# Top-2 gated LoRA layer folded into a LoRA feed-forward with residual

A Trainium2 kernel in raw Bass, and a series of changes to it. Each change is traced through the code, then its result is given.

The kernel first adds the scaled feed-forward LoRA product to the feed-forward weight (`ft`, `add_ft`), then multiplies the result by nine blocks of the first layer's weights (`m_block`) to get one merged matrix in `m_hi` and `m_lo`. A loop over four tiles of 512 rows then computes logits and low-rank features, picks two experts, scales the features by their gates and writes bias, product and residual to the output. Each fp32 operand of the products is split into a high and a low float32r part: the scalar engine makes the high parts, and the vector engine and GPSIMD make the low parts. The tensor engine accumulates into eight PSUM banks, and `FT_BANK`, `C_BANK`, `T_BANK`, the bank arguments of `m_block`, `hi_m` and `lo_m` and the `ob % 4` of `features` and `ranks` say which bank each step uses. The sync engine issues all loads and stores, and explicit semaphores such as `ft_product`, `ft_added`, `m_product` and `bank_read` order the engines.

## The reference

~~~python
import numpy as np
import jax
import jax.numpy as jnp
def _softmax(x, axis=-1):
    return jax.nn.softmax(x, axis=axis)
def _gelu(x):
    return jax.nn.gelu(x, approximate=True)
def _silu(x):
    return jax.nn.silu(x)
def _sigmoid(x):
    return jax.nn.sigmoid(x)
def _layernorm(x, axis=-1, eps=1e-05):
    m = jnp.mean(x, axis=axis, keepdims=True)
    v = jnp.var(x, axis=axis, keepdims=True)
    return (x - m) / jnp.sqrt(v + eps)
def _scatter_add(tgt, idx, src, axis=0):
    return tgt.at[idx].add(src)
def _segment_sum(src, seg, n):
    return jax.ops.segment_sum(src, seg, n)
kernel_name = 'mk_adaln_ffn_d1_seqx_r4_2dda2a'
def setup_inputs(seed: int=0):
    np.random.seed(seed)
    _w = jnp.asarray
    def _rec_inputs():
        import jax
        import jax.numpy as jnp
        _rk = jax.random.key(seed)
        x = -0.000125 + 0.9999 * jax.random.normal(jax.random.fold_in(_rk, 1), (32, 64, 1024), jnp.float32)
        _lenS = 64 - jax.random.randint(jax.random.fold_in(_rk, 7), (32,), 0, max(1, 64 // 4) + 1, jnp.int32)
        _lenS2 = 64 - jax.random.randint(jax.random.fold_in(_rk, 8), (32,), 0, max(1, 64 // 4) + 1, jnp.int32)
        itok_B_0_7 = jax.random.randint(jax.random.fold_in(_rk, 11), (32,), 0, 8, jnp.int32)
        return (x, itok_B_0_7)
    x, itok_B_0_7 = _rec_inputs()
    def _L0_cond_setup():
        import jax, jax.numpy as jnp
        import numpy as np
        TOP_K = 2
        LANG_BIAS = 5.0
        SCALING = 32.0 / 16.0
        LANGUAGE_PAD_ID = -1
        key = jax.random.key(seed)
        ks = jax.random.split(key, 6)
        B, T, D, O, E, R = (4, 512, 1024, 1024, 8, 16)
        x = jax.random.normal(ks[0], (B, T, D), dtype=jnp.float32)
        language_ids = jax.random.randint(ks[1], (B,), 0, E).astype(jnp.int64)
        W = jax.random.normal(ks[2], (O, D), dtype=jnp.float32) * (1.0 / np.sqrt(D))
        Wr = jax.random.normal(ks[3], (E, D), dtype=jnp.float32) * (1.0 / np.sqrt(D))
        A = jax.random.normal(ks[4], (E, R, D), dtype=jnp.float32) * (1.0 / np.sqrt(D))
        Bm = jax.random.normal(ks[5], (O, R), dtype=jnp.float32) * 0.0
        Bm = jnp.broadcast_to(Bm, (E, O, R)) + jax.random.normal(ks[5], (E, O, R), dtype=jnp.float32) * 0.02
        return {'x': x, 'language_ids': language_ids, 'W': W, 'Wr': Wr, 'A': A, 'B': Bm}
    _L0_cond_all = _L0_cond_setup()
    _L0_cond_in = {k: v for k, v in _L0_cond_all.items() if k in ('W', 'Wr', 'A', 'B')}
    del _L0_cond_all
    def _L0_ffn_setup():
        import jax, jax.numpy as jnp
        import numpy as np
        B_, S, D_IN, D_OUT = (4, 512, 1024, 1024)
        N, RANK, ALPHA = (8, 16, 32)
        SCALE = ALPHA / RANK
        key = jax.random.key(seed)
        kx, ka, kb, kw, kbias = jax.random.split(key, 5)
        x = jax.random.normal(kx, (B_, S, D_IN), dtype=jnp.float32)
        lora_A = jax.random.normal(ka, (N, RANK, D_IN), dtype=jnp.float32) * (1.0 / np.sqrt(D_IN))
        lora_B = jax.random.normal(kb, (N, D_OUT, RANK), dtype=jnp.float32) * (1.0 / np.sqrt(RANK))
        W = jax.random.normal(kw, (D_OUT, D_IN), dtype=jnp.float32) * (1.0 / np.sqrt(D_IN))
        bias = jax.random.normal(kbias, (D_OUT,), dtype=jnp.float32) * 0.01
        lora_weights = jnp.full((N,), 1.0 / N, dtype=jnp.float32)
        return {'x': x, 'lora_A': lora_A, 'lora_B': lora_B, 'W': W, 'bias': bias, 'lora_weights': lora_weights}
    _L0_ffn_all = _L0_ffn_setup()
    _L0_ffn_in = {k: v for k, v in _L0_ffn_all.items() if k in ('lora_A', 'lora_B', 'W', 'bias', 'lora_weights')}
    del _L0_ffn_all
    return {'x': x, 'itok_B_0_7': itok_B_0_7, 'L0_cond_W': _L0_cond_in['W'], 'L0_cond_Wr': _L0_cond_in['Wr'], 'L0_cond_A': _L0_cond_in['A'], 'L0_cond_B': _L0_cond_in['B'], 'L0_ffn_lora_A': _L0_ffn_in['lora_A'], 'L0_ffn_lora_B': _L0_ffn_in['lora_B'], 'L0_ffn_W': _L0_ffn_in['W'], 'L0_ffn_bias': _L0_ffn_in['bias'], 'L0_ffn_lora_weights': _L0_ffn_in['lora_weights']}
def reference(x, itok_B_0_7, L0_cond_W, L0_cond_Wr, L0_cond_A, L0_cond_B, L0_ffn_lora_A, L0_ffn_lora_B, L0_ffn_W, L0_ffn_bias, L0_ffn_lora_weights):
    import jax
    import jax.numpy as jnp
    def _L0_cond_ref(x, language_ids, W, Wr, A, B):
        import jax, jax.numpy as jnp
        import numpy as np
        TOP_K = 2
        LANG_BIAS = 5.0
        SCALING = 32.0 / 16.0
        LANGUAGE_PAD_ID = -1
        base = jnp.einsum('btd,od->bto', x, W)
        E = Wr.shape[0]
        logits = jnp.einsum('btd,ed->bte', x.astype(jnp.float32), Wr.astype(jnp.float32))
        expert_targets = language_ids
        valid = expert_targets >= 0
        tgt = jnp.where(valid, expert_targets, 0)
        bias = jax.nn.one_hot(tgt, E, dtype=logits.dtype) * LANG_BIAS
        bias = jnp.where(valid[:, None], bias, 0.0)
        logits = logits + bias[:, None, :]
        topw, topi = jax.lax.top_k(logits, TOP_K)
        weights = jax.nn.softmax(topw, axis=-1)
        gates = jnp.sum(jax.nn.one_hot(topi, E, dtype=weights.dtype) * weights[..., None], axis=-2)
        gates = gates.astype(x.dtype)
        h = jnp.einsum('btd,erd->bter', x, A)
        lora_out = jnp.einsum('bter,bte,eor->bto', h, gates, B)
        return base + SCALING * lora_out
    def _L0_ffn_ref(x, lora_A, lora_B, W, bias, lora_weights):
        import jax, jax.numpy as jnp
        import numpy as np
        B_, S, D_IN, D_OUT = (4, 512, 1024, 1024)
        N, RANK, ALPHA = (8, 16, 32)
        SCALE = ALPHA / RANK
        h = jnp.einsum('bsd,nrd->nbsr', x, lora_A)
        coef = (SCALE * lora_weights)[:, None, None]
        lora_out = jnp.einsum('nbsr,nor->bso', h, lora_B * coef)
        base = jnp.einsum('bsd,od->bso', x, W) + bias
        return base + lora_out
    x = x + _L0_ffn_ref(_L0_cond_ref(x, itok_B_0_7, L0_cond_W, L0_cond_Wr, L0_cond_A, L0_cond_B), L0_ffn_lora_A, L0_ffn_lora_B, L0_ffn_W, L0_ffn_bias, L0_ffn_lora_weights)
    return x
_drawn_inputs = setup_inputs
def setup_inputs(seed=0):
    import zlib
    import numpy as np
    out = dict(_drawn_inputs(seed))
    spreads = {'L0_ffn_lora_weights': (0.125, 0.2)}
    factors = {'L0_cond_Wr': 4.778, 'L0_ffn_bias': 8.0}
    for name, (base, spread) in spreads.items():
        noise = np.random.default_rng([zlib.crc32(name.encode()), seed]).standard_normal(out[name].shape)
        drawn = base * np.exp(spread * noise) if base else spread * noise
        out[name] = jnp.asarray(drawn.astype(out[name].dtype))
    for name, factor in factors.items():
        out[name] = (out[name] * factor).astype(out[name].dtype)
    return out
~~~

## The kernel

This version passes the check below.

~~~python
import concourse.bass as bass
from concourse import mybir
from contextlib import ExitStack
ROWS, D = 2048, 1024
P = 128
KD = D // P
E, R = 8, 16
ER = E * R
HALF = 512
NH = D // HALF
TILE = 512
TILES = ROWS // TILE
SUBS = TILE // P
SEQ = 64
KM = KD + 1
GROUP = 3
GROUPS = KM // GROUP
HR = ER + E
LANG_BIAS = 5.0
SCALING = 2.0
BELOW = -3.0e38
RAW = 4
STAGES = 4
M_BANKS = 6
C_BANK = [6, 7, 4, 5]
T_BANK = 6
FT_BANK = [4, 5, 6, 7, 1, 2, 3, 4] + [4 + (n - 7) % 4 for n in range(8, 16)]
WARM_UP = 9
PIECES = [("F00", 0), ("W0", 1), ("F01", 2), ("F02", 3), ("F03", 0), ("W1", 1), ("W2", 2),
          ("F10", 3), ("F11", 0), ("F12", 1), ("F13", 2), ("A", 3)]
X_SLOT = [3, 0, 1, 2]
def adaln_ffn(nc, x, ids, w_blocks, wr, a, lora_a, lora_b, ffn_w, bias, lora_weights, out):
    f32, f32r, i32 = mybir.dt.float32, mybir.dt.float32r, mybir.dt.int32
    ALU = mybir.AluOpType
    ACT = mybir.ActivationFunctionType
    AX = mybir.AxisListType
    slot_of, loaded = {}, {}
    fills = [0] * RAW
    for name, slot in PIECES:
        fills[slot] += 1
        slot_of[name], loaded[name] = slot, 16 * fills[slot]
    FILLS_X = [fills[s] + (GROUPS - 1) * (s < GROUP) for s in X_SLOT]
    M_BLOCKS = KM * NH
    ctx = ExitStack()
    with ctx:
        def sb(name, shape, dt=f32):
            return ctx.enter_context(nc.sbuf_tensor(name, shape, dt))
        def sem(name):
            return ctx.enter_context(nc.semaphore(name))
        raw = sb("raw", [P, RAW, 1024])
        m_hi = sb("m_hi", [P, KM, D], f32r)
        m_lo = sb("m_lo", [P, KM, D], f32r)
        fx_hi = sb("fx_hi", [P, 2, KD, 512], f32r)
        fx_lo = sb("fx_lo", [P, 2, KD, 512], f32r)
        w_hi = sb("w_hi", [P, GROUP, KD, P], f32r)
        w_lo = sb("w_lo", [P, GROUP, KD, P], f32r)
        aw = sb("aw", [P, KD, 2 * HR], f32r)
        wr_raw = sb("wr_raw", [P, KD, E])
        g_hi = sb("g_hi", [P, TILE], f32r)
        g_lo = sb("g_lo", [P, TILE], f32r)
        stage = sb("stage", [P, STAGES, TILE])
        h_part = sb("h_part", [P, SUBS, HR])
        hl = sb("hl", [P, SUBS, HR])
        gh = sb("gh", [P, SUBS, ER])
        ident = sb("ident", [P, P])
        coef = sb("coef", [P, 1])
        bias_col = sb("bias_col", [P, KD])
        ids_raw = sb("ids_raw", [P, ROWS // P], i32)
        ids_rank = sb("ids_rank", [P, ROWS // P])
        rank = sb("rank", [P, ROWS // P, E])
        lang = sb("lang", [P, ROWS // P, E])
        logits = sb("logits", [P, SUBS, E])
        rest = sb("rest", [P, SUBS, E])
        hit = sb("hit", [P, 2, SUBS, E])
        score = sb("score", [P, 2, SUBS, E])
        best = sb("best", [P, 2, SUBS])
        top = sb("top", [P, 2, SUBS])
        first = sb("first", [P, SUBS, E])
        second = sb("second", [P, SUBS, E])
        gap = sb("gap", [P, SUBS])
        expo = sb("expo", [P, SUBS])
        denom = sb("denom", [P, SUBS])
        inv = sb("inv", [P, SUBS])
        weight = sb("weight", [P, 2, SUBS])
        part = sb("part", [P, 2, SUBS, E])
        gates = sb("gates", [P, SUBS, E])
        ps = ctx.enter_context(nc.psum_tensor("ps", [P, 8, 512], f32))
        af_hi, af_lo = m_hi[:, KM - 1, :], m_lo[:, KM - 1, :]
        bf_hi, bf_lo = m_hi[:, KM - 2, :], m_lo[:, KM - 2, :]
        AF_STAGE, BF_STAGE = [0, 2], [1, 3]
        halves = [slice(h * HALF, (h + 1) * HALF) for h in range(NH)]
        raw_loaded = [sem(f"raw_loaded{s}") for s in range(RAW)]
        af_loaded = [sem(f"af_loaded{h}") for h in range(NH)]
        bf_loaded = [sem(f"bf_loaded{h}") for h in range(NH)]
        coef_loaded = sem("coef_loaded")
        wr_loaded = sem("wr_loaded")
        ids_loaded = sem("ids_loaded")
        bias_loaded = sem("bias_loaded")
        af_hi_done, af_lo_done = sem("af_hi_done"), sem("af_lo_done")
        bf_hi_done, bf_lo_done = sem("bf_hi_done"), sem("bf_lo_done")
        ft_hi_done = sem("ft_hi_done")
        ft0_even_lo = sem("ft0_even_lo")
        ft0_odd_lo = sem("ft0_odd_lo")
        ft1_lo = sem("ft1_lo")
        w_hi_done, w_lo_done = sem("w_hi_done"), sem("w_lo_done")
        w0_front_lo = sem("w0_front_lo")
        aw_hi_done, aw_lo_done = sem("aw_hi_done"), sem("aw_lo_done")
        x_hi_done, x_lo_done = sem("x_hi_done"), sem("x_lo_done")
        ft_product = sem("ft_product")
        ft_added = sem("ft_added")
        m_product = sem("m_product")
        m_hi_done = sem("m_hi_done")
        bank_read = sem("bank_read")
        ident_zero = sem("ident_zero")
        ident_ready = sem("ident_ready")
        rank_ready = sem("rank_ready")
        ids_ready = sem("ids_ready")
        lang_hit = sem("lang_hit")
        lang_ready = sem("lang_ready")
        h_product = sem("h_product")
        h_part_read = sem("h_part_read")
        hl_ready = sem("hl_ready")
        logits_ready = sem("logits_ready")
        top_ready = [sem(f"top_ready{i}") for i in range(2)]
        hit_ready = [sem(f"hit_ready{i}") for i in range(2)]
        score_ready = [sem(f"score_ready{i}") for i in range(2)]
        best_ready = [sem(f"best_ready{i}") for i in range(2)]
        chosen = [sem(f"chosen{i}") for i in range(2)]
        rest_ready = sem("rest_ready")
        gap_ready = sem("gap_ready")
        expo_ready = sem("expo_ready")
        denom_ready = sem("denom_ready")
        inv_ready = sem("inv_ready")
        weight_ready = [sem(f"weight_ready{i}") for i in range(2)]
        part_ready = sem("part_ready")
        gates_ready = sem("gates_ready")
        gh_ready = sem("gh_ready")
        g_turned = sem("g_turned")
        g_hi_done = sem("g_hi_done")
        g_lo_done = sem("g_lo_done")
        out_product = sem("out_product")
        x_staged = sem("x_staged")
        stage_free = [sem(f"stage_free{s}") for s in range(STAGES)]
        block = ctx.enter_context(nc.Block())
        @block.sync
        def _(sp):
            dram = {"A": a} | {f"W{d}": w_blocks[d] for d in range(GROUP)}
            dram |= {f"F{h}{q}": ffn_w[h, q] for h in range(NH) for q in range(KD // 2)}
            def load_low_rank(h):
                sp.dma_start(stage[:, AF_STAGE[h], :], lora_a[:, halves[h]]).then_inc(af_loaded[h], 16)
                if h == 0:
                    sp.dma_start(coef[:, :], lora_weights.rearrange("(e a) -> e a", a=1)
                                 .unsqueeze(1).to_broadcast([E, R, 1])).then_inc(coef_loaded, 16)
                sp.dma_start(stage[:, BF_STAGE[h], :], lora_b[:, halves[h]]).then_inc(bf_loaded[h], 16)
            ended = {"F03": [(ft0_even_lo, 1), (ft0_odd_lo, 1)], "W1": [(w_lo_done, 1), (w0_front_lo, 1)],
                     "W2": [(ft0_even_lo, 2), (ft0_odd_lo, 2)], "F10": [(ft0_even_lo, 3), (ft0_odd_lo, 3)],
                     "F11": [(ft0_even_lo, 4), (ft0_odd_lo, 4)], "F12": [(w_lo_done, 2)], "F13": [(w_lo_done, 3)],
                     "A": [(ft1_lo, 2)]}
            load_low_rank(0)
            for name, slot in PIECES:
                for s, count in ended.get(name, []):
                    sp.wait_ge(s, count)
                sp.dma_start(raw[:, slot, :], dram[name]).then_inc(raw_loaded[slot], 16)
                if name == "F00":
                    load_low_rank(1)
            sp.dma_start(wr_raw[:, :, :], wr).then_inc(wr_loaded, 16)
            for b in range(P // SEQ):
                sp.dma_start(ids_raw[SEQ * b:SEQ * (b + 1), :], ids[b, :].partition_broadcast(SEQ))\
                  .then_inc(ids_loaded, 16)
            sp.dma_start(bias_col[:, :], bias).then_inc(bias_loaded, 16)
            for d in range(GROUP, KM):
                if d < 2 * GROUP:
                    sp.wait_ge(ft1_lo, 2 * (d - GROUP) + 4)
                else:
                    sp.wait_ge(w_lo_done, d - GROUP + 1)
                sp.dma_start(raw[:, d % GROUP, :], w_blocks[d]).then_inc(raw_loaded[d % GROUP], 16)
            def load_x(t, used):
                for i in range(4):
                    sp.wait_ge(*used(i))
                    sp.dma_start(raw[:, X_SLOT[i], :], x[bass.ds(4 * t + i, 1), :, :]
                                 .rearrange("a p n -> (a p) n")).then_inc(raw_loaded[X_SLOT[i]], 16)
            def store(t):
                for ob in range(KD):
                    sp.wait_ge(bank_read, M_BLOCKS + KD * t + ob + 1)
                    sp.dma_start(out[bass.ds(KD * t + ob, 1), :, :].rearrange("a p n -> (a p) n"),
                                 stage[:, ob % STAGES, :]).then_inc(stage_free[ob % STAGES], 16)
            load_x(0, lambda i: (aw_lo_done, 2) if i == 0 else (w_lo_done, KM - GROUP + i))
            with sp.Fori(0, TILES - 1) as t:
                load_x(t + 1, lambda i: (x_lo_done, 4 * t + i + 1))
                store(t)
            store(TILES - 1)
            for s in range(STAGES):
                sp.wait_ge(stage_free[s], 16 + 16 * TILES * KD // STAGES)
        @block.scalar
        def _(act):
            def hi_af(h):
                act.wait_ge(af_loaded[h], 16)
                nc.scalar.activation(af_hi[:, halves[h]], stage[:, AF_STAGE[h], :], ACT.Copy).then_inc(af_hi_done, 1)
            def hi_bf(h):
                act.wait_ge(coef_loaded, 16)
                act.wait_ge(bf_loaded[h], 16)
                nc.scalar.activation(bf_hi[:, halves[h]], stage[:, BF_STAGE[h], :], ACT.Copy, scale=coef[:, 0:1])\
                  .then_inc(bf_hi_done, 1)
            def hi_ft(h, *chunks):
                for c in chunks:
                    half = halves[c % 2]
                    act.wait_ge(ft_added, KD * h + c + 1)
                    nc.scalar.activation(fx_hi[:, h, c, :], raw[:, slot_of[f"F{h}{c // 2}"], half],
                                         ACT.Copy).then_inc(ft_hi_done, 1)
            def hi_w(j, count):
                act.wait_ge(raw_loaded[slot_of[f"W{j}"] if isinstance(count, str) else j],
                            loaded[count] if isinstance(count, str) else count)
                nc.scalar.activation(w_hi[:, j, :, :].rearrange("p c n -> p (c n)"),
                                     raw[:, slot_of[f"W{j}"] if isinstance(count, str) else j, :],
                                     ACT.Copy).then_inc(w_hi_done, 1)
            def hi_m(n, d, h, b):
                act.wait_ge(m_product, n + 1)
                nc.scalar.activation(m_hi[:, bass.ds(d, 1), h * HALF:(h + 1) * HALF].rearrange("p a n -> p (a n)"),
                                     ps[:, b, :], ACT.Copy).then_inc(m_hi_done, 1)
            def hi_x(t, i, parity):
                act.wait_ge(raw_loaded[X_SLOT[i]], 16 * FILLS_X[i] + 16 * (t + 1))
                dst = fx_hi[:, bass.ds(parity, 1), 2 * i:2 * i + 2, :].rearrange("p a c n -> p (a c n)")
                nc.scalar.activation(dst, raw[:, X_SLOT[i], :], ACT.Copy).then_inc(x_hi_done, 1)
            hi_af(0)
            hi_bf(0)
            hi_af(1)
            hi_ft(0, 0, 1)
            hi_bf(1)
            hi_w(0, "W0")
            hi_ft(0, 2, 3, 4, 5, 6, 7)
            hi_w(1, "W1")
            hi_w(2, "W2")
            hi_m(0, 0, 0, 0)
            hi_ft(1, 0, 1, 2, 3)
            hi_m(1, 1, 0, 1)
            hi_ft(1, 4, 5, 6, 7)
            hi_m(2, 2, 0, 2)
            act.wait_ge(raw_loaded[slot_of["A"]], loaded["A"])
            nc.scalar.activation(aw[:, :, 0:ER], raw[:, slot_of["A"], :].rearrange("p (c n) -> p c n", c=KD),
                                 ACT.Copy).then_inc(aw_hi_done, 1)
            act.wait_ge(wr_loaded, 16)
            nc.scalar.activation(aw[:, :, ER:HR], wr_raw[:, :, :], ACT.Copy).then_inc(aw_hi_done, 1)
            with act.Fori(1, GROUPS) as g:
                for j in range(GROUP):
                    hi_m(2 * GROUP * g - GROUP + j, GROUP * (g - 1) + j, 1, GROUP + j)
                    hi_w(j, 16 * fills[j] + 16 * g)
                for j in range(GROUP):
                    hi_m(2 * GROUP * g + j, GROUP * g + j, 0, j)
            for j in range(GROUP):
                for i in ((0, 1), (2,), (3,))[j]:
                    hi_x(0, i, 0)
                hi_m(M_BLOCKS - GROUP + j, KM - GROUP + j, 1, GROUP + j)
            def window(t):
                for s in range(SUBS):
                    act.wait_ge(h_product, SUBS * t + s + 1)
                    nc.scalar.activation(h_part[:, s, :], ps[:, C_BANK[s], HR:2 * HR], ACT.Copy)\
                      .then_inc(h_part_read, 1)
                act.wait_ge(gap_ready, t + 1)
                nc.scalar.activation(expo[:, :], gap[:, :], ACT.Exp).then_inc(expo_ready, 1)
                act.wait_ge(g_turned, t + 1)
                nc.scalar.activation(g_hi[:, :], ps[:, T_BANK, :], ACT.Copy).then_inc(g_hi_done, 1)
            with act.Fori(0, TILES - 1) as t:
                window(t)
                for i in range(4):
                    hi_x(t + 1, i, (t + 1) % 2)
            window(TILES - 1)
        @block.gpsimd
        def _(pool):
            def lo(dst, src, hi, hi_ready, count, done):
                pool.wait_ge(hi_ready, count)
                nc.gpsimd.tensor_tensor(dst, src, hi.bitcast(f32), ALU.subtract).then_inc(done, 1)
            def lo_ft(h, c, done):
                lo(fx_lo[:, h, c, :], raw[:, slot_of[f"F{h}{c // 2}"], halves[c % 2]], fx_hi[:, h, c, :],
                   ft_hi_done, KD * h + c + 1, done)
            def lo_w(j, slot, count, start=0):
                lo(w_lo[:, j, start:, :].rearrange("p c n -> p (c n)"), raw[:, slot, start * P:],
                   w_hi[:, j, start:, :].rearrange("p c n -> p (c n)"), w_hi_done, count, w_lo_done)
            for s in range(STAGES):
                pool.sem_inc(stage_free[s], 16)
            nc.gpsimd.memset(ident[:, :], 0.0).then_inc(ident_zero, 1)
            pool.wait_ge(ident_zero, 1)
            nc.gpsimd.affine_select(out=ident[:, :], in_=ident[:, :], compare_op=ALU.not_equal, fill=1.0,
                                    base=0, pattern=[[-1, P]], channel_multiplier=1).then_inc(ident_ready, 1)
            lo_ft(0, 0, ft0_even_lo)
            lo_w(0, slot_of["W0"], 1, start=KD // 2)
            for c in (2, 4, 6):
                lo_ft(0, c, ft0_even_lo)
            lo_w(1, slot_of["W1"], 2)
            lo_w(2, slot_of["W2"], 3)
            for c in range(KD):
                lo_ft(1, c, ft1_lo)
            lo(aw[:, :, HR:HR + ER], raw[:, slot_of["A"], :].rearrange("p (c n) -> p c n", c=KD), aw[:, :, 0:ER],
               aw_hi_done, 1, aw_lo_done)
            lo(aw[:, :, HR + ER:2 * HR], wr_raw[:, :, :], aw[:, :, ER:HR], aw_hi_done, 2, aw_lo_done)
            with pool.Fori(1, GROUPS) as g:
                for j in range(GROUP):
                    lo_w(j, j, GROUP * g + j + 1)
            with pool.Fori(0, TILES // 2) as pair:
                for par in range(2):
                    t = 2 * pair + par
                    for i in range(4):
                        lo(fx_lo[:, par, 2 * i:2 * i + 2, :].rearrange("p c n -> p (c n)"), raw[:, X_SLOT[i], :],
                           fx_hi[:, par, 2 * i:2 * i + 2, :].rearrange("p c n -> p (c n)"),
                           x_hi_done, 4 * t + i + 1, x_lo_done)
                    pool.wait_ge(x_lo_done, 4 * t + 4)
                    for ob in range(KD):
                        pool.wait_ge(stage_free[ob % STAGES], 16 * (KD // STAGES) * t + 16 * (ob // STAGES + 1))
                        nc.gpsimd.tensor_tensor(stage[:, ob % STAGES, :], fx_hi[:, par, ob, :].bitcast(f32),
                                                fx_lo[:, par, ob, :].bitcast(f32), ALU.add).then_inc(x_staged, 1)
        @block.vector
        def _(dve):
            mult, add, eq = ALU.mult, ALU.add, ALU.is_equal
            def lo_af(h):
                dve.wait_ge(af_hi_done, h + 1)
                nc.vector.tensor_tensor(af_lo[:, halves[h]], stage[:, AF_STAGE[h], :],
                                        af_hi[:, halves[h]].bitcast(f32), ALU.subtract).then_inc(af_lo_done, 1)
            def lo_bf(h):
                dve.wait_ge(bf_hi_done, h + 1)
                nc.vector.scalar_tensor_tensor(out=bf_lo[:, halves[h]], in0=stage[:, BF_STAGE[h], :],
                                               scalar=coef[:, 0:1], in1=bf_hi[:, halves[h]].bitcast(f32),
                                               op0=mult, op1=ALU.subtract).then_inc(bf_lo_done, 1)
            def add_ft(h, *chunks):
                for c in chunks:
                    piece = f"F{h}{c // 2}"
                    half = raw[:, slot_of[piece], halves[c % 2]]
                    dve.wait_ge(raw_loaded[slot_of[piece]], loaded[piece])
                    dve.wait_ge(ft_product, KD * h + c + 1)
                    nc.vector.scalar_tensor_tensor(out=half, in0=ps[:, FT_BANK[KD * h + c], :], scalar=SCALING,
                                                   in1=half, op0=mult, op1=add).then_inc(ft_added, 1)
            def lo_ft0(c):
                dve.wait_ge(ft_hi_done, c + 1)
                nc.vector.tensor_tensor(fx_lo[:, 0, c, :], raw[:, slot_of[f"F0{c // 2}"], halves[c % 2]],
                                        fx_hi[:, 0, c, :].bitcast(f32), ALU.subtract).then_inc(ft0_odd_lo, 1)
            def lo_m(n, d, h, b):
                cols = m_hi[:, bass.ds(d, 1), h * HALF:(h + 1) * HALF].rearrange("p a n -> p (a n)")
                dst = m_lo[:, bass.ds(d, 1), h * HALF:(h + 1) * HALF].rearrange("p a n -> p (a n)")
                dve.wait_ge(m_hi_done, n + 1)
                nc.vector.tensor_tensor(dst, ps[:, b, :], cols.bitcast(f32), ALU.subtract).then_inc(bank_read, 1)
            lo_af(0)
            lo_bf(0)
            add_ft(0, 0, 1)
            lo_af(1)
            lo_ft0(1)
            lo_bf(1)
            front = w_hi[:, 0, 0:KD // 2, :].rearrange("p c n -> p (c n)")
            dve.wait_ge(w_hi_done, 1)
            nc.vector.tensor_tensor(w_lo[:, 0, 0:KD // 2, :].rearrange("p c n -> p (c n)"),
                                    raw[:, slot_of["W0"], 0:KD // 2 * P], front.bitcast(f32), ALU.subtract)\
              .then_inc(w0_front_lo, 1)
            add_ft(0, 2, 3, 4)
            lo_ft0(3)
            add_ft(0, 5, 6)
            lo_ft0(5)
            add_ft(0, 7)
            lo_ft0(7)
            lo_m(0, 0, 0, 0)
            add_ft(1, 0, 1, 2, 3)
            lo_m(1, 1, 0, 1)
            add_ft(1, 4, 5, 6, 7)
            lo_m(2, 2, 0, 2)
            for e in range(E):
                ins = nc.vector.memset(rank[:, :, e:e + 1], float(E - e))
            ins.then_inc(rank_ready, 1)
            dve.wait_ge(ids_loaded, 16 * P // SEQ)
            nc.vector.tensor_scalar(ids_rank[:, :], ids_raw[:, :], -1.0, float(E), mult, add).then_inc(ids_ready, 1)
            dve.wait_ge(rank_ready, 1)
            dve.wait_ge(ids_ready, 1)
            nc.vector.tensor_tensor(lang[:, :, :], rank[:, :, :],
                                    ids_rank[:, :].unsqueeze(2).to_broadcast([P, ROWS // P, E]), eq)\
              .then_inc(lang_hit, 1)
            dve.wait_ge(lang_hit, 1)
            nc.vector.tensor_scalar(lang[:, :, :], lang[:, :, :], LANG_BIAS, None, mult).then_inc(lang_ready, 1)
            with dve.Fori(1, GROUPS) as g:
                for j in range(GROUP):
                    lo_m(2 * GROUP * g - GROUP + j, GROUP * (g - 1) + j, 1, GROUP + j)
                for j in range(GROUP):
                    lo_m(2 * GROUP * g + j, GROUP * g + j, 0, j)
            for j in range(GROUP):
                lo_m(M_BLOCKS - GROUP + j, KM - GROUP + j, 1, GROUP + j)
            dve.wait_ge(lang_ready, 1)
            dve.wait_ge(bias_loaded, 16)
            def spread(v):
                return v.unsqueeze(2).to_broadcast([P, SUBS, E])
            def choose(t, i, src):
                nc.vector.tensor_reduce(top[:, i, :], src[:, :, :], AX.X, ALU.max).then_inc(top_ready[i], 1)
                dve.wait_ge(top_ready[i], t + 1)
                nc.vector.tensor_tensor(hit[:, i, :, :], src[:, :, :], spread(top[:, i, :]), eq)\
                  .then_inc(hit_ready[i], 1)
                dve.wait_ge(hit_ready[i], t + 1)
                nc.vector.tensor_tensor(score[:, i, :, :], hit[:, i, :, :], rank[:, 0:SUBS, :], mult)\
                  .then_inc(score_ready[i], 1)
                dve.wait_ge(score_ready[i], t + 1)
                nc.vector.tensor_reduce(best[:, i, :], score[:, i, :, :], AX.X, ALU.max).then_inc(best_ready[i], 1)
                dve.wait_ge(best_ready[i], t + 1)
                nc.vector.tensor_tensor((first, second)[i][:, :, :], score[:, i, :, :], spread(best[:, i, :]), eq)\
                  .then_inc(chosen[i], 1)
                dve.wait_ge(chosen[i], t + 1)
            def window(t):
                for s in range(SUBS):
                    dve.wait_ge(h_part_read, SUBS * t + s + 1)
                    nc.vector.tensor_tensor(hl[:, s, :], ps[:, C_BANK[s], 0:HR], h_part[:, s, :], add)\
                      .then_inc(hl_ready, 1)
                dve.wait_ge(hl_ready, SUBS * t + SUBS)
                nc.vector.tensor_tensor(logits[:, :, :], hl[:, :, ER:HR], lang[:, bass.ds(SUBS * t, SUBS), :], add)\
                  .then_inc(logits_ready, 1)
                dve.wait_ge(logits_ready, t + 1)
                choose(t, 0, logits)
                nc.vector.scalar_tensor_tensor(out=rest[:, :, :], in0=first[:, :, :], scalar=BELOW,
                                               in1=logits[:, :, :], op0=mult, op1=add).then_inc(rest_ready, 1)
                dve.wait_ge(rest_ready, t + 1)
                choose(t, 1, rest)
                nc.vector.tensor_tensor(gap[:, :], top[:, 1, :], top[:, 0, :], ALU.subtract).then_inc(gap_ready, 1)
                dve.wait_ge(expo_ready, t + 1)
                nc.vector.tensor_scalar(denom[:, :], expo[:, :], 1.0, None, add).then_inc(denom_ready, 1)
                dve.wait_ge(denom_ready, t + 1)
                nc.vector.reciprocal(inv[:, :], denom[:, :]).then_inc(inv_ready, 1)
                dve.wait_ge(inv_ready, t + 1)
                nc.vector.tensor_scalar(weight[:, 0, :], inv[:, :], SCALING, None, mult).then_inc(weight_ready[0], 1)
                dve.wait_ge(weight_ready[0], t + 1)
                nc.vector.tensor_tensor(weight[:, 1, :], expo[:, :], weight[:, 0, :], mult)\
                  .then_inc(weight_ready[1], 1)
                dve.wait_ge(weight_ready[1], t + 1)
                for i in range(2):
                    ins = nc.vector.tensor_tensor(part[:, i, :, :], (first, second)[i][:, :, :],
                                                  spread(weight[:, i, :]), mult)
                ins.then_inc(part_ready, 1)
                dve.wait_ge(part_ready, t + 1)
                nc.vector.tensor_tensor(gates[:, :, :], part[:, 0, :, :], part[:, 1, :, :], add)\
                  .then_inc(gates_ready, 1)
                dve.wait_ge(gates_ready, t + 1)
                for s in range(SUBS):
                    ins = nc.vector.tensor_tensor(
                        gh[:, s, :].rearrange("p (e r) -> p e r", r=R),
                        hl[:, s, 0:ER].rearrange("p (e r) -> p e r", r=R),
                        gates[:, s, :].unsqueeze(2).to_broadcast([P, E, R]), mult)
                ins.then_inc(gh_ready, 1)
                dve.wait_ge(g_hi_done, t + 1)
                nc.vector.tensor_tensor(g_lo[:, :], ps[:, T_BANK, :], g_hi[:, :].bitcast(f32), ALU.subtract)\
                  .then_inc(g_lo_done, 1)
                for ob in range(KD):
                    dve.wait_ge(out_product, KD * t + ob + 1)
                    dve.wait_ge(x_staged, KD * t + ob + 1)
                    st = stage[:, ob % STAGES, :]
                    nc.vector.scalar_tensor_tensor(out=st, in0=ps[:, ob % 4, :], scalar=bias_col[:, ob:ob + 1],
                                                   in1=st, op0=add, op1=add).then_inc(bank_read, 1)
            with dve.Fori(0, TILES) as t:
                window(t)
        @block.tensor
        def _(pe):
            def ft(h, *chunks):
                for c in chunks:
                    n = KD * h + c
                    before = [m for m in range(n) if FT_BANK[m] == FT_BANK[n]]
                    if before:
                        pe.wait_ge(ft_added, before[-1] + 1)
                    cols, dst = slice(c * P, (c + 1) * P), ps[:, FT_BANK[n], :]
                    pe.wait_ge(bf_hi_done, h + 1)
                    pe.wait_ge(af_hi_done, c // 4 + 1)
                    nc.tensor.matmul(dst, af_hi[:, cols], bf_hi[:, halves[h]], start=True, stop=False)
                    pe.wait_ge(af_lo_done, c // 4 + 1)
                    nc.tensor.matmul(dst, af_lo[:, cols], bf_hi[:, halves[h]], start=False, stop=False)
                    pe.wait_ge(bf_lo_done, h + 1)
                    nc.tensor.matmul(dst, af_hi[:, cols], bf_lo[:, halves[h]], start=False, stop=True)\
                      .then_inc(ft_product, 1)
            def m_block(j, h, b, arriving=False):
                for c in range(KD):
                    if arriving and h == 0:
                        if c in (2, 4, 6):
                            ft(1, c // 2 - 1)
                        pe.wait_ge(ft_hi_done, c + 1)
                        if c % (KD // 2) == 0:
                            pe.wait_ge(w_lo_done if c else w0_front_lo, 1)
                    if arriving and h == 1:
                        pe.wait_ge(ft1_lo, c + 1)
                    nc.tensor.matmul(ps[:, b, :], w_lo[:, j, c, :], fx_hi[:, h, c, :], start=(c == 0), stop=False)
                    if arriving and h == 0:
                        pe.wait_ge(ft0_odd_lo if c % 2 else ft0_even_lo, c // 2 + 1)
                    nc.tensor.matmul(ps[:, b, :], w_hi[:, j, c, :], fx_lo[:, h, c, :], start=False, stop=False)
                for c in range(KD):
                    ins = nc.tensor.matmul(ps[:, b, :], w_hi[:, j, c, :], fx_hi[:, h, c, :],
                                           start=False, stop=(c == KD - 1))
                ins.then_inc(m_product, 1)
            pe.wait_ge(ident_ready, 1)
            for _ in range(WARM_UP):
                nc.tensor.matmul(ps[:, 7, 0:P], ident[:, :], ident[:, :], start=True, stop=True)
            ft(0, *range(KD))
            m_block(0, 0, 0, arriving=True)
            ft(1, 3)
            pe.wait_ge(ft_added, KD)
            pe.wait_ge(w_lo_done, 2)
            m_block(1, 0, 1)
            ft(1, *range(4, KD))
            pe.wait_ge(w_lo_done, 3)
            m_block(2, 0, 2)
            pe.wait_ge(ft_added, NH * KD)
            for j in range(GROUP):
                m_block(j, 1, GROUP + j, arriving=(j == 0))
            with pe.Fori(1, GROUPS) as g:
                for h in range(NH):
                    for j in range(GROUP):
                        if h == 0:
                            pe.wait_ge(w_lo_done, GROUP * g + j + 1)
                        pe.wait_ge(bank_read, 2 * GROUP * (g - 1) + GROUP * h + j + 1)
                        m_block(j, h, GROUP * h + j)
            def h_and_logits(t, par, n):
                s, c, low = n // (2 * KD), n // 2 % KD, n % 2
                rows, dst = slice(s * P, (s + 1) * P), ps[:, C_BANK[s], 0:2 * HR]
                if s == 2 and n % (2 * KD) == 0:
                    pe.wait_ge(bank_read, M_BLOCKS)
                if not low:
                    nc.tensor.matmul(dst, fx_hi[:, par, c, rows], aw[:, c, :], start=(c == 0), stop=False)
                    return
                ins = nc.tensor.matmul(dst[:, HR:2 * HR], fx_lo[:, par, c, rows], aw[:, c, 0:HR],
                                       start=False, stop=(c == KD - 1))
                if c == KD - 1:
                    ins.then_inc(h_product, 1)
            def features(t, ob, par):
                cols, dst = slice(ob * P, (ob + 1) * P), ps[:, ob % 4, :]
                pe.wait_ge(bank_read, M_BLOCKS - 3 + KD * t + ob)
                products = [(low, high, c) for c in range(KD) for low, high in ((m_lo, fx_hi), (m_hi, fx_lo))]
                products += [(m_hi, fx_hi, c) for c in range(KD)]
                for i, (m, fx, c) in enumerate(products):
                    nc.tensor.matmul(dst, m[:, c, cols], fx[:, par, c, :], start=(i == 0), stop=False)
                    if ob == 0:
                        for n in range(SUBS * 2 * KD * i // len(products), SUBS * 2 * KD * (i + 1) // len(products)):
                            h_and_logits(t, par, n)
            def turn(t):
                pe.wait_ge(gh_ready, t + 1)
                for s in range(SUBS):
                    ins = nc.tensor.transpose(ps[:, T_BANK, s * P:(s + 1) * P], gh[:, s, :], ident[:, :])
                ins.then_inc(g_turned, 1)
            def ranks(ob):
                cols, dst = slice(ob * P, (ob + 1) * P), ps[:, ob % 4, :]
                nc.tensor.matmul(dst, m_lo[:, KD, cols], g_hi[:, :], start=False, stop=False)
                nc.tensor.matmul(dst, m_hi[:, KD, cols], g_lo[:, :], start=False, stop=False)
                nc.tensor.matmul(dst, m_hi[:, KD, cols], g_hi[:, :], start=False, stop=True)\
                  .then_inc(out_product, 1)
            pe.wait_ge(aw_lo_done, 2)
            with pe.Fori(0, TILES // 2) as pair:
                for par in range(2):
                    t = 2 * pair + par
                    pe.wait_ge(x_lo_done, 4 * t + 4)
                    for ob in range(KD):
                        features(t, ob, par)
                        if ob == 2:
                            turn(t)
                        if ob == 3:
                            pe.wait_ge(g_lo_done, t + 1)
                            for n in range(3):
                                ranks(n)
                        if ob >= 3:
                            ranks(ob)
def kernel(x, itok_B_0_7, L0_cond_W, L0_cond_Wr, L0_cond_A, L0_cond_B, L0_ffn_lora_A, L0_ffn_lora_B, L0_ffn_W,
           L0_ffn_bias, L0_ffn_lora_weights):
    import numpy as np
    import concourse.bacc as bacc
    from concourse.bass_utils import run_bass_kernel_spmd
    n = np.asarray
    xt = n(x).reshape(TILES, TILE, KD // 2, 2, P).transpose(0, 2, 4, 3, 1).reshape(-1, P, 1024)
    w = n(L0_cond_W).reshape(KD, P, KD, P).transpose(2, 1, 0, 3).reshape(KD, P, 1024)
    b = n(L0_cond_B).transpose(1, 0, 2).reshape(KD, P, ER).transpose(1, 0, 2).reshape(1, P, 1024)
    arrays = {
        "x": xt,
        "ids": n(itok_B_0_7).reshape(-1, P // SEQ).T,
        "w_blocks": np.concatenate([w, b]),
        "wr": n(L0_cond_Wr).reshape(E, KD, P).transpose(2, 1, 0),
        "a": n(L0_cond_A).reshape(ER, KD, P).transpose(2, 1, 0).reshape(P, 1024),
        "lora_a": n(L0_ffn_lora_A).reshape(ER, D),
        "lora_b": n(L0_ffn_lora_B).transpose(0, 2, 1).reshape(ER, D),
        "ffn_w": n(L0_ffn_W).reshape(NH, HALF, KD // 2, 2, P).transpose(0, 2, 4, 3, 1).reshape(NH, KD // 2, P, 1024),
        "bias": n(L0_ffn_bias).reshape(KD, P).T,
        "lora_weights": n(L0_ffn_lora_weights),
    }
    nc = bacc.Bacc("TRN2", target_bir_lowering=False, num_devices=1)
    args, given = [], {}
    for name, v in arrays.items():
        v = np.ascontiguousarray(v)
        given[f"in_{name}"] = v
        args.append(nc.dram_tensor(f"in_{name}", v.shape, mybir.dt.from_np(v.dtype), kind="ExternalInput").ap())
    args.append(nc.dram_tensor("out_t", (TILES * KD, P, TILE), mybir.dt.float32, kind="ExternalOutput").ap())
    adaln_ffn(nc, *args)
    got = run_bass_kernel_spmd(nc, [given], core_ids=[0]).results[0]["out_t"]
    return got.reshape(TILES, KD, P, TILE).transpose(0, 3, 1, 2).reshape(n(x).shape)
~~~

## The check

Each version is built for the chip and then run in the instruction-level simulator with its race detector on. The run must end, and the outputs must be finite and agree with the reference within bounds. A version can fail by a data race (a PSUM bank conflict among them), a semaphore race, a deadlock, NaN or inf, wrong values, a read of memory that it has not written, or a refusal by the build. The simulator fills memory that was never written with NaN and refuses most reads of bytes that still belong to an earlier tile.

## Change 1, to the kernel above

~~~diff
--- before.py
+++ after.py
@@ -24,8 +24,9 @@
 M_BANKS = 6
 C_BANK = [6, 7, 4, 5]
 T_BANK = 6
-FT_BANK = [4, 5, 6, 7, 1, 2, 3, 4] + [4 + (n - 7) % 4 for n in range(8, 16)]
-WARM_UP = 9
+FT_BANK = [4, 5, 6, 7, 1, 2, 3, 4, 5, 6, 7, 1, 4, 5, 6, 7]
+M_BANK0 = [0, 2, 1]
+WARM_UP = 7
 PIECES = [("F00", 0), ("W0", 1), ("F01", 2), ("F02", 3), ("F03", 0), ("W1", 1), ("W2", 2),
           ("F10", 3), ("F11", 0), ("F12", 1), ("F13", 2), ("A", 3)]
 X_SLOT = [3, 0, 1, 2]
@@ -353,11 +354,11 @@
             lo_ft0(5)
             add_ft(0, 7)
             lo_ft0(7)
-            lo_m(0, 0, 0, 0)
+            lo_m(0, 0, 0, M_BANK0[0])
             add_ft(1, 0, 1, 2, 3)
-            lo_m(1, 1, 0, 1)
+            lo_m(1, 1, 0, M_BANK0[1])
             add_ft(1, 4, 5, 6, 7)
-            lo_m(2, 2, 0, 2)
+            lo_m(2, 2, 0, M_BANK0[2])
             for e in range(E):
                 ins = nc.vector.memset(rank[:, :, e:e + 1], float(E - e))
             ins.then_inc(rank_ready, 1)
@@ -465,8 +466,8 @@
             def m_block(j, h, b, arriving=False):
                 for c in range(KD):
                     if arriving and h == 0:
-                        if c in (2, 4, 6):
-                            ft(1, c // 2 - 1)
+                        if 2 <= c < 6:
+                            ft(1, c - 2)
                         pe.wait_ge(ft_hi_done, c + 1)
                         if c % (KD // 2) == 0:
                             pe.wait_ge(w_lo_done if c else w0_front_lo, 1)
@@ -484,14 +485,14 @@
             for _ in range(WARM_UP):
                 nc.tensor.matmul(ps[:, 7, 0:P], ident[:, :], ident[:, :], start=True, stop=True)
             ft(0, *range(KD))
-            m_block(0, 0, 0, arriving=True)
-            ft(1, 3)
+            m_block(0, 0, M_BANK0[0], arriving=True)
             pe.wait_ge(ft_added, KD)
             pe.wait_ge(w_lo_done, 2)
-            m_block(1, 0, 1)
+            m_block(1, 0, M_BANK0[1])
             ft(1, *range(4, KD))
+            pe.wait_ge(ft_added, KD + 4)
             pe.wait_ge(w_lo_done, 3)
-            m_block(2, 0, 2)
+            m_block(2, 0, M_BANK0[2])
             pe.wait_ge(ft_added, NH * KD)
             for j in range(GROUP):
                 m_block(j, 1, GROUP + j, arriving=(j == 0))
~~~

The diff rewrites `FT_BANK`, runs `ft(1, 0)` to `ft(1, 3)` inside the first `m_block`, takes the bank of the first three blocks from `M_BANK0` in the tensor and vector streams, and shortens the warm-up. Two things are to be checked: whether `ft_added` at `KD + 4` covers the last `add_ft` read of bank 1 before `m_block(2, 0, M_BANK0[2])`, and whether each `hi_m` reads the bank its `m_block` wrote.

`FT_BANK` now holds 1 at indices 4 and 11, so the last product in bank 1 is `ft(1, 3)`. The vector engine adds products 0 to 7 and then runs `add_ft(1, 0, 1, 2, 3)`, so its read of product 11 raises `ft_added` to 12. `pe.wait_ge(ft_added, KD + 4)` waits for 12, and this place holds.

`m_block(1, 0, M_BANK0[1])` writes bank 2 and raises `m_product` to 2. The scalar stream still says `hi_m(1, 1, 0, 1)`, which waits for `m_product` 2 and reads `ps[:, 1, :]`. Meanwhile the tensor engine waits for `ft_added` 12 and `w_lo_done` 3, and starts `m_block(2, 0, M_BANK0[2])` in bank 1. Neither count depends on that `hi_m`. The Trainium skill's page "PSUM — Partial Sum Buffer" says that two engines on one bank and quadrant collide.

Two more faults lie later: `hi_m(2, 2, 0, 2)` reads the other wrong bank, and in the loop's first round `m_block(1, 0, 1)` waits for `bank_read` 2 although bank 1 is released by the third `lo_m`.

Verdict: it fails with a data race.

Result: the version failed with a data race.

~~~text
PsumBankConflict: PSUM bank conflict (core 0): Activation READ(ps) and the earlier PE WRITE(ps) both use PSUM bank 1, partitions 0-31, and nothing orders them: the earlier instruction is PE instruction #110 and engine Activation is only synchronized with PE instructions through #91. Two engines may not access one 2048-byte PSUM bank within the same 32-partition quadrant at the same time, reads included and whether or not their bytes overlap (here partitions 0-127 on PE and 0-127 on Activation): the bank is one single-ported RAM per partition and the hardware does not arbitrate. On trn2 the NEFF runs to completion and NRT reports TRAINIUM_NC_ERROR_TYPE_PSUM_COLLISION (NRT_EXEC_COMPLETED_WITH_ERR, code 1004), a colliding read can return corrupted data and a colliding Activation or DVE write is mostly dropped; measured for every pairing of a PE write, an Activation read or write and a DVE read or write in one block, clean across quadrants and across banks. Order the two with a semaphore wait, or put them on different banks. (neuron-cc's scheduler fences such pairs, in a pass concourse does not run; Tile serializes the accesses to each PSUM bank.)
[cut]
~~~

## Change 2, to the kernel above

~~~diff
--- before.py
+++ after.py
@@ -24,8 +24,9 @@
 M_BANKS = 6
 C_BANK = [6, 7, 4, 5]
 T_BANK = 6
-FT_BANK = [4, 5, 6, 7, 1, 2, 3, 4] + [4 + (n - 7) % 4 for n in range(8, 16)]
-WARM_UP = 9
+FT_BANK = [4, 5, 6, 7, 1, 2, 3, 4, 5, 6, 7, 1, 4, 5, 6, 7]
+M_BANK0 = [0, 2, 1]
+WARM_UP = 7
 PIECES = [("F00", 0), ("W0", 1), ("F01", 2), ("F02", 3), ("F03", 0), ("W1", 1), ("W2", 2),
           ("F10", 3), ("F11", 0), ("F12", 1), ("F13", 2), ("A", 3)]
 X_SLOT = [3, 0, 1, 2]
@@ -148,10 +149,10 @@
             dram |= {f"F{h}{q}": ffn_w[h, q] for h in range(NH) for q in range(KD // 2)}
             def load_low_rank(h):
                 sp.dma_start(stage[:, AF_STAGE[h], :], lora_a[:, halves[h]]).then_inc(af_loaded[h], 16)
+                sp.dma_start(stage[:, BF_STAGE[h], :], lora_b[:, halves[h]]).then_inc(bf_loaded[h], 16)
                 if h == 0:
                     sp.dma_start(coef[:, :], lora_weights.rearrange("(e a) -> e a", a=1)
                                  .unsqueeze(1).to_broadcast([E, R, 1])).then_inc(coef_loaded, 16)
-                sp.dma_start(stage[:, BF_STAGE[h], :], lora_b[:, halves[h]]).then_inc(bf_loaded[h], 16)
             ended = {"F03": [(ft0_even_lo, 1), (ft0_odd_lo, 1)], "W1": [(w_lo_done, 1), (w0_front_lo, 1)],
                      "W2": [(ft0_even_lo, 2), (ft0_odd_lo, 2)], "F10": [(ft0_even_lo, 3), (ft0_odd_lo, 3)],
                      "F11": [(ft0_even_lo, 4), (ft0_odd_lo, 4)], "F12": [(w_lo_done, 2)], "F13": [(w_lo_done, 3)],
@@ -230,11 +231,11 @@
             hi_ft(0, 2, 3, 4, 5, 6, 7)
             hi_w(1, "W1")
             hi_w(2, "W2")
-            hi_m(0, 0, 0, 0)
+            hi_m(0, 0, 0, M_BANK0[0])
             hi_ft(1, 0, 1, 2, 3)
-            hi_m(1, 1, 0, 1)
+            hi_m(1, 1, 0, M_BANK0[1])
             hi_ft(1, 4, 5, 6, 7)
-            hi_m(2, 2, 0, 2)
+            hi_m(2, 2, 0, M_BANK0[2])
             act.wait_ge(raw_loaded[slot_of["A"]], loaded["A"])
             nc.scalar.activation(aw[:, :, 0:ER], raw[:, slot_of["A"], :].rearrange("p (c n) -> p c n", c=KD),
                                  ACT.Copy).then_inc(aw_hi_done, 1)
@@ -353,11 +354,11 @@
             lo_ft0(5)
             add_ft(0, 7)
             lo_ft0(7)
-            lo_m(0, 0, 0, 0)
+            lo_m(0, 0, 0, M_BANK0[0])
             add_ft(1, 0, 1, 2, 3)
-            lo_m(1, 1, 0, 1)
+            lo_m(1, 1, 0, M_BANK0[1])
             add_ft(1, 4, 5, 6, 7)
-            lo_m(2, 2, 0, 2)
+            lo_m(2, 2, 0, M_BANK0[2])
             for e in range(E):
                 ins = nc.vector.memset(rank[:, :, e:e + 1], float(E - e))
             ins.then_inc(rank_ready, 1)
@@ -465,8 +466,8 @@
             def m_block(j, h, b, arriving=False):
                 for c in range(KD):
                     if arriving and h == 0:
-                        if c in (2, 4, 6):
-                            ft(1, c // 2 - 1)
+                        if 2 <= c < 6:
+                            ft(1, c - 2)
                         pe.wait_ge(ft_hi_done, c + 1)
                         if c % (KD // 2) == 0:
                             pe.wait_ge(w_lo_done if c else w0_front_lo, 1)
~~~

The diff rewrites `FT_BANK`, moves the `lora_b` load ahead of `coef`, passes `M_BANK0` to the first `hi_m` and `lo_m` calls, and issues `ft(1, 0)` to `ft(1, 3)` inside the first `m_block`. Two things are to be checked: whether each `ft` chunk is issued once, so that `ft_product` counts match `add_ft`, and whether the first three `m_block` calls write the banks `hi_m` and `lo_m` read.

With `if 2 <= c < 6:` the first `m_block` issues `ft(1, 0)` to `ft(1, 3)`, and the tensor stream still has `ft(1, 3)` on the line after that block. Product 11 is thus computed twice, `ft_product` ends at 17, and `FT_BANK[11]` is bank 1. `add_ft` for product 11 waits for `ft_product` 12, which the first copy reaches, and then reads bank 1. Of `ft_added` the second copy waits only for 5, and the next waits are `ft_added` 8 and `w_lo_done` 2. Then `m_block(1, 0, 1)` writes bank 1 too. Product 11's read is the twelfth addition, so none of these writes is ordered against it: the vector engine can read bank 1 while the tensor engine writes it.

The second place fails as well. `hi_m` and `lo_m` take block 1 from bank 2 and block 2 from bank 1, while the tensor stream still has `m_block(1, 0, 1)` and `m_block(2, 0, 2)`. That is met later, because `hi_m(1, 1, 0, M_BANK0[1])` stands behind `hi_ft(1, 0, 1, 2, 3)`, which needs `ft_added` 12.

Verdict: it fails with a data race.

Result: the version failed with a data race.

~~~text
PsumBankConflict: PSUM bank conflict (core 0): DVE READ(ps) and the earlier PE WRITE(ps) both use PSUM bank 1, partitions 0-31, and nothing orders them: the earlier instruction is PE instruction #84 and engine DVE is only synchronized with PE instructions through #67. Two engines may not access one 2048-byte PSUM bank within the same 32-partition quadrant at the same time, reads included and whether or not their bytes overlap (here partitions 0-127 on PE and 0-127 on DVE): the bank is one single-ported RAM per partition and the hardware does not arbitrate. On trn2 the NEFF runs to completion and NRT reports TRAINIUM_NC_ERROR_TYPE_PSUM_COLLISION (NRT_EXEC_COMPLETED_WITH_ERR, code 1004), a colliding read can return corrupted data and a colliding Activation or DVE write is mostly dropped; measured for every pairing of a PE write, an Activation read or write and a DVE read or write in one block, clean across quadrants and across banks. Order the two with a semaphore wait, or put them on different banks. (neuron-cc's scheduler fences such pairs, in a pass concourse does not run; Tile serializes the accesses to each PSUM bank.)
[cut]
~~~

## Change 3, to the kernel above

~~~diff
--- before.py
+++ after.py
@@ -500,7 +500,7 @@
                     for j in range(GROUP):
                         if h == 0:
                             pe.wait_ge(w_lo_done, GROUP * g + j + 1)
-                        pe.wait_ge(bank_read, 2 * GROUP * (g - 1) + GROUP * h + j + 1)
+                        pe.wait_ge(bank_read, 2 * GROUP * g + GROUP * h + j - 2)
                         m_block(j, h, GROUP * h + j)
             def h_and_logits(t, par, n):
                 s, c, low = n // (2 * KD), n // 2 % KD, n % 2
~~~

The diff raises by three the `bank_read` count for which the tensor engine waits before each `m_block` in its `Fori` over groups. Two things are to be checked: whether the vector engine's `lo_m` calls can reach that count without needing the block that waits for it, and whether the count covers the last read of bank `GROUP * h + j` in every round.

Number the blocks n = 6g + 3h + j, the order in which the tensor engine makes them and in which `lo_m` releases them. The new count is n − 2, reached once `lo_m` has run for block n − 3. That `lo_m` needs `hi_m` of block n − 3, which needs `m_product` n − 2, raised by a block three places earlier. For `h == 0` the `w_lo_done` wait already needs `hi_w(j, ...)`, which follows this same `hi_m` in the scalar loop. In round 1 the count 4 also puts the vector engine past `ids_loaded`, whose DMAs the sync engine issues after `ft1_lo` 2, before any loop block is needed. Nothing in the chain needs block n.

Each bank `GROUP * h + j` was last used by block n − 6, and its `lo_m` raises `bank_read` to n − 5. The scalar read comes before that, since `lo_m` waits for `m_hi_done`. The counts are 4 to 9 in round 1 and 10 to 15 in round 2, against needed values of 1 to 6 and 7 to 12, so both reads precede the write.

Verdict: it passes the check.

Result: the version passed the check.

## Change 4, on top of change 3

~~~diff
--- before.py
+++ after.py
@@ -24,8 +24,9 @@
 M_BANKS = 6
 C_BANK = [6, 7, 4, 5]
 T_BANK = 6
-FT_BANK = [4, 5, 6, 7, 1, 2, 3, 4] + [4 + (n - 7) % 4 for n in range(8, 16)]
-WARM_UP = 9
+FT_BANK = [4, 5, 6, 7, 1, 2, 3, 4, 5, 6, 7, 1, 4, 5, 6, 7]
+M_BANK0 = [0, 2, 1]
+WARM_UP = 7
 PIECES = [("F00", 0), ("W0", 1), ("F01", 2), ("F02", 3), ("F03", 0), ("W1", 1), ("W2", 2),
           ("F10", 3), ("F11", 0), ("F12", 1), ("F13", 2), ("A", 3)]
 X_SLOT = [3, 0, 1, 2]
@@ -148,10 +149,10 @@
             dram |= {f"F{h}{q}": ffn_w[h, q] for h in range(NH) for q in range(KD // 2)}
             def load_low_rank(h):
                 sp.dma_start(stage[:, AF_STAGE[h], :], lora_a[:, halves[h]]).then_inc(af_loaded[h], 16)
+                sp.dma_start(stage[:, BF_STAGE[h], :], lora_b[:, halves[h]]).then_inc(bf_loaded[h], 16)
                 if h == 0:
                     sp.dma_start(coef[:, :], lora_weights.rearrange("(e a) -> e a", a=1)
                                  .unsqueeze(1).to_broadcast([E, R, 1])).then_inc(coef_loaded, 16)
-                sp.dma_start(stage[:, BF_STAGE[h], :], lora_b[:, halves[h]]).then_inc(bf_loaded[h], 16)
             ended = {"F03": [(ft0_even_lo, 1), (ft0_odd_lo, 1)], "W1": [(w_lo_done, 1), (w0_front_lo, 1)],
                      "W2": [(ft0_even_lo, 2), (ft0_odd_lo, 2)], "F10": [(ft0_even_lo, 3), (ft0_odd_lo, 3)],
                      "F11": [(ft0_even_lo, 4), (ft0_odd_lo, 4)], "F12": [(w_lo_done, 2)], "F13": [(w_lo_done, 3)],
@@ -230,11 +231,11 @@
             hi_ft(0, 2, 3, 4, 5, 6, 7)
             hi_w(1, "W1")
             hi_w(2, "W2")
-            hi_m(0, 0, 0, 0)
+            hi_m(0, 0, 0, M_BANK0[0])
             hi_ft(1, 0, 1, 2, 3)
-            hi_m(1, 1, 0, 1)
+            hi_m(1, 1, 0, M_BANK0[1])
             hi_ft(1, 4, 5, 6, 7)
-            hi_m(2, 2, 0, 2)
+            hi_m(2, 2, 0, M_BANK0[2])
             act.wait_ge(raw_loaded[slot_of["A"]], loaded["A"])
             nc.scalar.activation(aw[:, :, 0:ER], raw[:, slot_of["A"], :].rearrange("p (c n) -> p c n", c=KD),
                                  ACT.Copy).then_inc(aw_hi_done, 1)
@@ -353,11 +354,11 @@
             lo_ft0(5)
             add_ft(0, 7)
             lo_ft0(7)
-            lo_m(0, 0, 0, 0)
+            lo_m(0, 0, 0, M_BANK0[0])
             add_ft(1, 0, 1, 2, 3)
-            lo_m(1, 1, 0, 1)
+            lo_m(1, 1, 0, M_BANK0[1])
             add_ft(1, 4, 5, 6, 7)
-            lo_m(2, 2, 0, 2)
+            lo_m(2, 2, 0, M_BANK0[2])
             for e in range(E):
                 ins = nc.vector.memset(rank[:, :, e:e + 1], float(E - e))
             ins.then_inc(rank_ready, 1)
@@ -465,8 +466,8 @@
             def m_block(j, h, b, arriving=False):
                 for c in range(KD):
                     if arriving and h == 0:
-                        if c in (2, 4, 6):
-                            ft(1, c // 2 - 1)
+                        if 2 <= c < 6:
+                            ft(1, c - 2)
                         pe.wait_ge(ft_hi_done, c + 1)
                         if c % (KD // 2) == 0:
                             pe.wait_ge(w_lo_done if c else w0_front_lo, 1)
@@ -484,14 +485,14 @@
             for _ in range(WARM_UP):
                 nc.tensor.matmul(ps[:, 7, 0:P], ident[:, :], ident[:, :], start=True, stop=True)
             ft(0, *range(KD))
-            m_block(0, 0, 0, arriving=True)
-            ft(1, 3)
+            m_block(0, 0, M_BANK0[0], arriving=True)
             pe.wait_ge(ft_added, KD)
             pe.wait_ge(w_lo_done, 2)
-            m_block(1, 0, 1)
+            m_block(1, 0, M_BANK0[1])
             ft(1, *range(4, KD))
+            pe.wait_ge(ft_added, KD + 4)
             pe.wait_ge(w_lo_done, 3)
-            m_block(2, 0, 2)
+            m_block(2, 0, M_BANK0[2])
             pe.wait_ge(ft_added, NH * KD)
             for j in range(GROUP):
                 m_block(j, 1, GROUP + j, arriving=(j == 0))
~~~

The diff rewrites `FT_BANK`, puts the first three blocks in `M_BANK0` banks on all three engines, issues `ft(1, 0)` to `ft(1, 3)` inside the first `m_block`, adds a `ft_added` wait, and reorders the `coef` and `lora_b` loads. Two things are to be checked: whether the `bank_read` wait in the first `Fori` round covers the blocks now in banks 1 and 2, and whether `KD + 4` covers bank 1's last `add_ft` read.

`M_BANK0` is `[0, 2, 1]`, so block 1 sits in bank 2 and block 2 in bank 1; `m_block`, `hi_m` and `lo_m` all take it from that list. The `lo_m` calls release them at `bank_read` 2 and 3. In round `g` = 1 the loop writes bank 1 after `bank_read` 5 and bank 2 after 6, so both releases are covered.

Bank 1 holds products 4 and 11, added fifth and twelfth; `KD + 4` is 12, so `m_block(2, 0, M_BANK0[2])` follows both reads. The count is reachable: `add_ft(1, 0, 1, 2, 3)` needs `lo_m` of block 0, `ft_product` 12 and the loads of `F10` and `F11`, and of the tensor engine's work these need only what is issued inside or before the first block. Bank 2 holds product 5 alone, covered by `ft_added` 8.

The `ft` chunks inside the first `m_block` use banks 5, 6, 7 and 1 and wait for `ft_added` 2, 3, 4 and 5, all from the first half. They are issued once, as the line `ft(1, 3)` is gone. `coef` has its own semaphore, and `hi_bf` waits for `coef_loaded` and `bf_loaded[h]` in either load order.

Verdict: it passes the check.

Result: the version passed the check.

## Change 5, on top of change 4

~~~diff
--- before.py
+++ after.py
@@ -490,7 +490,6 @@
             pe.wait_ge(w_lo_done, 2)
             m_block(1, 0, M_BANK0[1])
             ft(1, *range(4, KD))
-            pe.wait_ge(ft_added, KD + 4)
             pe.wait_ge(w_lo_done, 3)
             m_block(2, 0, M_BANK0[2])
             pe.wait_ge(ft_added, NH * KD)
~~~

The diff removes the tensor engine's wait for `ft_added` at `KD + 4`, which stood between `ft(1, *range(4, KD))` and `m_block(2, 0, M_BANK0[2])`. Two things are to be checked: whether the waits that remain order the `add_ft` read of product 11 in bank 1 before that `m_block` writes the bank, and whether `ft_added` at `NH * KD` still covers banks 3 to 5 before the second-half blocks.

In the version it starts from, `FT_BANK[11]` and `M_BANK0[2]` are both 1. The vector engine reads product 11 in `add_ft(1, 0, 1, 2, 3)`, and that read raises `ft_added` to 12. Between `m_block(1, 0, M_BANK0[1])` and `m_block(2, 0, M_BANK0[2])` the tensor engine now meets only the waits inside `ft(1, *range(4, KD))` and `pe.wait_ge(w_lo_done, 3)`. Products 12 to 15 use banks 4 to 7, whose previous products are 7, 8, 9 and 10, so those waits are for 8, 9, 10 and 11. `w_lo_done` 3 comes from GPSIMD's `lo_w(2, slot_of["W2"], 3)`, which needs `hi_w(2, "W2")` on the scalar engine, a step ahead of `hi_m` for block 0. It does not depend on the twelfth addition.

The highest count known is 11, one short, so the first matmul of the block can write bank 1 while the vector engine reads product 11 there.

`ft_added` at `NH * KD` is 16 and covers product 6 in bank 3 and the last products of banks 4 and 5, added thirteenth and fourteenth. That wait stands after the failing block.

Verdict: it fails with a data race.

Result: the version failed with a data race.

~~~text
PsumBankConflict: PSUM bank conflict (core 0): PE WRITE(ps) and the earlier DVE READ(ps) both use PSUM bank 1, partitions 0-31, and nothing orders them: the earlier instruction is DVE instruction #22 and engine PE is only synchronized with DVE instructions through #21. Two engines may not access one 2048-byte PSUM bank within the same 32-partition quadrant at the same time, reads included and whether or not their bytes overlap (here partitions 0-127 on DVE and 0-127 on PE): the bank is one single-ported RAM per partition and the hardware does not arbitrate. On trn2 the NEFF runs to completion and NRT reports TRAINIUM_NC_ERROR_TYPE_PSUM_COLLISION (NRT_EXEC_COMPLETED_WITH_ERR, code 1004), a colliding read can return corrupted data and a colliding Activation or DVE write is mostly dropped; measured for every pairing of a PE write, an Activation read or write and a DVE read or write in one block, clean across quadrants and across banks. Order the two with a semaphore wait, or put them on different banks. (neuron-cc's scheduler fences such pairs, in a pass concourse does not run; Tile serializes the accesses to each PSUM bank.)
[cut]
~~~

## Change 6, to the kernel above

~~~diff
--- before.py
+++ after.py
@@ -24,8 +24,9 @@
 M_BANKS = 6
 C_BANK = [6, 7, 4, 5]
 T_BANK = 6
-FT_BANK = [4, 5, 6, 7, 1, 2, 3, 4] + [4 + (n - 7) % 4 for n in range(8, 16)]
-WARM_UP = 9
+FT_BANK = [4, 5, 6, 7, 1, 2, 3, 4, 5, 6, 7, 1, 4, 5, 6, 7]
+M_BANK0 = [0, 2, 1]
+WARM_UP = 8
 PIECES = [("F00", 0), ("W0", 1), ("F01", 2), ("F02", 3), ("F03", 0), ("W1", 1), ("W2", 2),
           ("F10", 3), ("F11", 0), ("F12", 1), ("F13", 2), ("A", 3)]
 X_SLOT = [3, 0, 1, 2]
~~~

The diff gives `FT_BANK` an explicit list with new banks for products 11 to 15, defines `M_BANK0`, and shortens the warm-up from nine matmuls to eight. Two things are to be checked: whether the `ft_added` waits inside `ft` cover the earlier product in each reused bank, and whether `add_ft` has read product 11 from bank 1 before `m_block(1, 0, 1)` writes that bank.

`ft` waits for `before[-1] + 1`, where `before` lists earlier products in the same bank. Products 8 to 11 take banks 5, 6, 7 and 1 and wait for 2, 3, 4 and 5; products 12 to 15 take banks 4 to 7 and wait for 8, 9, 10 and 11. `add_ft` runs in product order, so each count means that the earlier product in that bank has been read, and the reuse between products holds.

Product 11 is issued by `ft(1, 3)` after the first block and now lands in bank 1. Its reader is `add_ft(1, 0, 1, 2, 3)` on the vector engine, whose last read is the twelfth addition. The tensor engine goes on to `pe.wait_ge(ft_added, KD)`, which is 8, then `w_lo_done` 2, then `m_block(1, 0, 1)`, whose first matmul overwrites bank 1. Neither count needs additions 9 to 12, so the write and the read can meet. The Trainium skill's page "PSUM — Partial Sum Buffer" says the hardware does not arbitrate there. `M_BANK0` is used by no line, and the warm-up results are never read.

Verdict: it fails with a data race.

Result: the version failed with a data race.

~~~text
PsumBankConflict: PSUM bank conflict (core 0): DVE READ(ps) and the earlier PE WRITE(ps) both use PSUM bank 1, partitions 0-31, and nothing orders them: the earlier instruction is PE instruction #82 and engine DVE is only synchronized with PE instructions through #68. Two engines may not access one 2048-byte PSUM bank within the same 32-partition quadrant at the same time, reads included and whether or not their bytes overlap (here partitions 0-127 on PE and 0-127 on DVE): the bank is one single-ported RAM per partition and the hardware does not arbitrate. On trn2 the NEFF runs to completion and NRT reports TRAINIUM_NC_ERROR_TYPE_PSUM_COLLISION (NRT_EXEC_COMPLETED_WITH_ERR, code 1004), a colliding read can return corrupted data and a colliding Activation or DVE write is mostly dropped; measured for every pairing of a PE write, an Activation read or write and a DVE read or write in one block, clean across quadrants and across banks. Order the two with a semaphore wait, or put them on different banks. (neuron-cc's scheduler fences such pairs, in a pass concourse does not run; Tile serializes the accesses to each PSUM bank.)
[cut]
~~~

## Change 7, to the kernel above

~~~diff
--- before.py
+++ after.py
@@ -24,8 +24,9 @@
 M_BANKS = 6
 C_BANK = [6, 7, 4, 5]
 T_BANK = 6
-FT_BANK = [4, 5, 6, 7, 1, 2, 3, 4] + [4 + (n - 7) % 4 for n in range(8, 16)]
-WARM_UP = 9
+FT_BANK = [4, 5, 6, 7, 1, 2, 3, 4, 5, 6, 7, 1, 4, 5, 6, 7]
+M_BANK0 = [0, 2, 1]
+WARM_UP = 7
 PIECES = [("F00", 0), ("W0", 1), ("F01", 2), ("F02", 3), ("F03", 0), ("W1", 1), ("W2", 2),
           ("F10", 3), ("F11", 0), ("F12", 1), ("F13", 2), ("A", 3)]
 X_SLOT = [3, 0, 1, 2]
~~~

The diff replaces the computed tail of `FT_BANK` with listed banks, adds the constant `M_BANK0`, and lowers `WARM_UP` from nine to seven. Two things are to be checked: whether the wait for `ft_added` at `KD` ahead of `m_block(1, 0, 1)` covers every `add_ft` read of bank 1, and whether `ft` finds each bank's previous product already read under the new list.

Index 4 and index 11 of the new `FT_BANK` are both 1. `add_ft` raises `ft_added` once per product in order, so bank 1 is read by the fifth and the twelfth addition. After `ft(1, 3)`, which writes product 11, the tensor engine executes `pe.wait_ge(ft_added, KD)` with `KD` equal to 8. The fifth addition is covered; the twelfth is not. The vector engine reaches 8 at `add_ft(0, 7)`, and before product 11 it still has `lo_ft0(7)`, `lo_m(0, 0, 0, 0)` and three other additions. The other wait, `w_lo_done` 2, concerns GPSIMD's split of `W1`. So `m_block(1, 0, 1)` can write bank 1 before or during the vector engine's read of product 11, and the two collide in that bank.

Between products the list is safe. Products 8 to 15 wait for 2, 3, 4, 5, 8, 9, 10 and 11, each one more than the index of the last product in that bank. `M_BANK0` is read nowhere, and the seven warm-up matmuls write only bank 7, which `ft(0, 3)` later starts afresh.

Verdict: it fails with a data race.

Result: the version failed with a data race.

~~~text
PsumBankConflict: PSUM bank conflict (core 0): DVE READ(ps) and the earlier PE WRITE(ps) both use PSUM bank 1, partitions 0-31, and nothing orders them: the earlier instruction is PE instruction #81 and engine DVE is only synchronized with PE instructions through #67. Two engines may not access one 2048-byte PSUM bank within the same 32-partition quadrant at the same time, reads included and whether or not their bytes overlap (here partitions 0-127 on PE and 0-127 on DVE): the bank is one single-ported RAM per partition and the hardware does not arbitrate. On trn2 the NEFF runs to completion and NRT reports TRAINIUM_NC_ERROR_TYPE_PSUM_COLLISION (NRT_EXEC_COMPLETED_WITH_ERR, code 1004), a colliding read can return corrupted data and a colliding Activation or DVE write is mostly dropped; measured for every pairing of a PE write, an Activation read or write and a DVE read or write in one block, clean across quadrants and across banks. Order the two with a semaphore wait, or put them on different banks. (neuron-cc's scheduler fences such pairs, in a pass concourse does not run; Tile serializes the accesses to each PSUM bank.)
[cut]
~~~
